# Layer norm, decayed grouped linear attention, LoRA-mixed gate layer, residual add

A Trainium2 kernel in raw Bass, and a series of changes to it. Each change is traced through the code, then its result is given.

Each engine runs its own program inside one block, and semaphores alone order them; `credit` starts many of them at one, so that `after(k)` = k + 2 means item k is done. Every batch opens with a prologue that normalises eight tiles of `x`, builds the LoRA-mixed gate layer and computes the decay rows. Eight groups of eight chunk steps follow, in which PE forms scores, states and projections, and ACT and DVE or Pool split operands into a high part and a remainder for the three matmuls of `mm3`. DVE adds each group's output projection into the eight tiles of `acc`. A closing loop multiplies `acc` by the gate layer, adds `x` on Pool and stores each tile.

## The inputs

The reference program's inputs, by name, type and shape:

~~~text
L0_attn_hidden_states: float32 [2, 1024, 512]
L0_attn_Wq: float32 [4096, 512]
L0_attn_Wk: float32 [1024, 512]
L0_attn_Wv: float32 [1024, 512]
L0_attn_Wo: float32 [512, 4096]
L0_attn_Wg: float32 [4096, 512]
L0_attn_Win: float32 [32, 512]
L0_attn_dt_bias: float32 [32]
L0_attn_A_log_bias: float32 [32]
L0_attn_gnorm_w: float32 [128]
L0_ffn_gate: float32 [8, 16]
L0_ffn_kernel: float32 [512, 512]
L0_ffn_bias: float32 [512]
L0_ffn_lora_A: float32 [16, 32, 512]
L0_ffn_lora_B: float32 [16, 512, 32]
L0_ffn_lora_A_shared: float32 [32, 512]
L0_ffn_lora_B_shared: float32 [512, 32]
~~~

## The kernel

This version passes the check below. Parts that the changes do not touch are left out, as marked.

~~~python
from contextlib import ExitStack
import numpy as np
import concourse.bass as bass
from concourse import mybir
from concourse.alu_op_type import AluOpType as ALU
ACT = mybir.ActivationFunctionType
F32 = mybir.dt.float32
F32R = mybir.dt.float32r
P = 128
BATCH, SEQ, HID = 2, 1024, 512
HEADS, GROUPS, D = 32, 8, 128
R = HEADS // GROUPS
KT = HID // P
C = 128
CH = SEQ // C
UNIT = 512
CU = UNIT // C
STEPS = GROUPS * CH
NLORA, RANK = 16, 32
LB = 4
NT = NLORA * RANK // P
KERN = 4
QGKV, WO = 10, 4
SLABS = QGKV + WO
STREAM = KERN + GROUPS * SLABS
RING = 4
SLOT = [m % RING for m in range(SLABS)]
PER_GROUP = [SLOT.count(r) for r in range(RING)]
USES = [1 + len(range(r, QGKV, RING)) + PER_GROUP[r] * (GROUPS - 1) + 1 for r in range(RING)]
BACK = [2, 2, 6, 6] + [RING] * (SLABS - RING)
LN_EPS = 1e-5
RMS_EPS = 1e-5
G_MIN = -43.0
FILL = -1e30
def after(k):
    return k + 2
def fin_done(k):
    return after(k) + CH
def build(nc, x, wstream, kern, win, lora_a, lora_b, shared_a, shared_b, gate, dt_bias, a_log, gnorm,
          bias, cos_t, sin_t, cos_n, sin_n, consts, out):
    ctx = ExitStack()
    with ctx:
        def sb(name, cols, dt=F32, rows=P):
            return ctx.enter_context(nc.sbuf_tensor(name, [rows, cols], dt))
        def sem(name):
            return ctx.enter_context(nc.semaphore(name))
        gl_dram = nc.dram_tensor("gate_layer", (BATCH * SEQ, HID), F32, kind="Internal").ap()
        cum_dram = nc.dram_tensor("decay_rows", (BATCH * 2 * P, C), F32, kind="Internal").ap()
# ... lines 49 to 96 left out
        pS, pY, pZ, pC, pO, pQ, pG, pK = [
            ctx.enter_context(nc.psum_tensor(n, [P, 512], F32))
# ... lines 99 to 104 left out
        def slab(w, k):
            return w[:, k * 512:(k + 1) * 512]
        def chunk_of(v, s):
            return v[:, s // CU, :, (s % CU) * C:(s % CU + 1) * C]
        def heads(t):
            return t.rearrange("p (h t) -> p h t", h=R)
        ahead_v = ahead[:, :].rearrange("p (k c h) -> p k c h", k=2, c=CH)
        scal_v = scal[:, :].rearrange("p (k c h) -> p k c h", k=2, c=CH)
        NEG, W = range(2)
        DT, CD = range(2)
# ... lines 115 to 135 left out
        SK, SA, SB, SX = QGKV, 8, 4, 2
# ... lines 137 to 158 left out
        pool_names = ("mask", "qsum", "q_lo", "q_decayed", "gated_rms", "y_lo", "silu")
        (g_mask, g_q, g_ql, g_qe, g_t, g_yl, g_silu) = pool_sems = [sem("pool_" + n) for n in pool_names]
        ln_stat, ln_mv, ln_lnv, ln_rstd, ln_xn, ln_tr, ln_xh, ln_xl = [
            sem("ln_" + n) for n in ("stat", "mv", "lnv", "rstd", "xn", "tr", "xh", "xl")]
        p0 = {n: sem("p0_" + n) for n in (
            "win_hi", "win_lo", "shared_hi", "ash_lo", "shared_lo", "mix", "logits", "logits_sb", "logits_t", "a_eff", "b_eff", "ab_hi", "ab_lo",
            "z", "abs", "u", "w", "ln_w", "d", "rd", "lr", "lru", "tiny", "soft", "dt", "exp_a", "g",
            "cum", "cum_sb", "neg_cum", "last", "rows_sb", "chunk_decay", "rest", "exp_rest", "w_state")}
        ax_pe, ax_hi, ax_lo, gl_pe, gl_z, gl_c, gl_e, gl_u, gl_s, gl_g = [
            sem("gl_" + n) for n in ("ax", "ax_hi", "ax_lo", "pe", "z", "clamp", "exp", "ln", "sigm", "gated")]
        fin_m, fin_a = sem("fin_mul"), sem("fin_add")
        block = ctx.enter_context(nc.Block())
        o_late = [(QGKV + h, h) for h in (2, 3)]
        def replaced(s, last):
            if s == 0:
                return [(QGKV + h, h) for h in (0, 1)]
            if 2 <= s < CH - 1 and not last:
                return [(2 * (s - 2) + i, WO + 2 * (s - 2) + i) for i in range(2)]
            return []
        def prologue_order():
            return list(enumerate(first_slabs))
        first_slabs = [0, 1, 8, 9, 2, 3, 4, 5, 6, 7]
        def nth(k):
            return first_slabs.index(k)
        gl_res = [tq, tr]
        gl_pre = [gcb, dec]
        gl_sig = [sg, yw]
        gl_bank = [pQ, pG]
        k_cum = gb[:, 768:1024]
        rest = gb[:, 0:256]
        def a_cat(w):
            return w[:, SA * 512:(SA + 2) * 512].rearrange("p (m r) -> p m r", r=2 * RANK)
        def a_shared(w):
            return a_cat(w)[:, :, RANK:2 * RANK].rearrange("p (k q) r -> p k q r", q=LB)
        def b_shared(w):
            return w[RANK:2 * RANK, SB * 512:(SB + LB) * 512].rearrange("p (q o) -> p q o", q=LB)
        ash_all = ash.unsqueeze(2).to_broadcast([P, KT, LB, RANK])
        bsh_all = bsh.unsqueeze(1).to_broadcast([RANK, LB, HID])
        p0_const = sem("p0_const")
        ones_done = sem("ones_done")
        passed = sem("passed")
        def x_hi(f, act, b, i):
            act.wait_ge(ln_tr, after(b * CH + i))
            f(xh_v[:, :, i * C:(i + 1) * C], [pS, pY][i % 2][:, :].rearrange("p (k t) -> p k t", k=KT), ACT.Copy
              ).then_inc(ln_xh, 1)
        def credit(eng, sems):
            for s_ in sems:
                eng.sem_inc(s_, 1)
        @block.sync
        def _(sp):
            for dst, src in ((cst[:, :], consts[:, 0:4 * P]), (cosT[:, :], cos_t), (sinT[:, :], sin_t),
                             (cosN[:, :], cos_n), (sinN[:, :], sin_n), (gnc[:, :], gnorm)):
                sp.dma_start(dst, src).then_inc(cst_in, 16)
            def tile_back(b, tiles):
                for i in tiles:
                    rows = bass.ds((b * CH + i) * P, P)
                    sp.dma_start(q32[:, i * 512:(i + 1) * 512], gl_dram[rows, :]).then_inc(fin_in[i], 16)
                    sp.dma_start(s32[:, i * 512:(i + 1) * 512], x[rows, :]).then_inc(fin_in[i], 16)
            def decay_rows(c, T, row):
                if c > 0:
                    sp.wait_ge(a_eg, after(T + c - 2))
                    sp.wait_ge(g_mask, after(T + c - 2))
                sp.dma_start(gb[:, (c % 2) * 512:(c % 2 + 1) * 512],
                             cum_rows[bass.ds(row, 1), :].to_broadcast([P, R * C])).then_inc(gb_in[c % 2], 16)
            def slab_load(n, slot, back, src):
                if back:
                    sp.wait_ge(v_wl, after(n - back))
                sp.dma_start(raw[:, slot * 512:(slot + 1) * 512], src).then_inc(raw_in[slot], 16)
            def steps(b, g, last):
                T = b * STEPS + g * CH
                N = b * STREAM + KERN + g * SLABS + QGKV
                row = b * (CH * GROUPS) + g
                for s in range(CH):
                    ms = [m for _, m in (replaced(0, last) + o_late if s == 0 else []) + replaced(s + 1, last)]
                    if s > 0:
                        decay_rows(s + 1, T, row + (s + 1) * GROUPS if s < CH - 1 else row + 1
                                   ) if not (last and s == CH - 1) else None
                    for m in ms:
                        slab_load(N + m, SLOT[m], BACK[m], wstream[bass.ds((g * SLABS + QGKV + m) * P, P), :])
                    if s == 0:
                        decay_rows(1, T, row + GROUPS)
            with sp.Fori(0, BATCH) as b:
                def x_tile(i):
                    sp.wait_ge(fin_m, fin_done(b * CH + i - CH))
                    sp.dma_start(xt[i], x[bass.ds((b * CH + i) * P, P), :]).then_inc(x_in[i], 16)
                for i in range(2):
                    x_tile(i)
                for s_, value in (
                        (v_st, after(b * STEPS - 1)), (pe_cs, after(b * STEPS - 1)),
                        (pe_s, after(b * STEPS - 1)),
                        (fin_a, fin_done(b * CH + CU - 1 - CH)),
                        (out_safe[0], after(b - 1))):
                    sp.wait_ge(s_, value)
                    sp.sem_inc(passed, 1)
                for dst, src in (
                        (bsh, shared_b), (ash, shared_a.rearrange("p (k r) -> p k r", k=KT)),
                        (gateP, gate[bass.ds(b * P, P), :].rearrange("p (t b) -> p t b", t=NT)),
                        (delta, consts[:, 4 * P:4 * P + RANK]),
                        (la, lora_a.rearrange("(t p) i -> p t i", p=P)),
                        (lb, lora_b.rearrange("(t p) o -> p t o", p=P)),
                        (win32, win), (biasB, bias.to_broadcast([P, HID])),
                        (dtbB, dt_bias.to_broadcast([P, HEADS])),
                        (expA, a_log.to_broadcast([P, HEADS]))):
                    sp.dma_start(dst, src).then_inc(lora_in, 16)
                for i in range(2, CH):
                    x_tile(i)
# ... lines 265 to 267 left out
                def gate_layer_out(tiles):
                    for i in tiles:
                        sp.wait_ge(gl_g, after(b * CH + i))
                        sp.dma_start(gl_dram[bass.ds((b * CH + i) * P, P), :], gl_res[i % 2][:, :]
                                     ).then_inc(gl_out[i % 2], 16)
                def first_load(pairs):
                    for m, k in pairs:
                        slab_load(b * STREAM + KERN + m, m % RING, RING, wstream[k * P:(k + 1) * P, :])
                order = prologue_order()
                first_load(order[0:4])
                gate_layer_out(range(CH - 2))
                first_load(order[4:8])
                sp.wait_ge(p0["rows_sb"], b + 1)
                for k in range(2):
                    sp.dma_start(cum_dram[bass.ds((b * 2 + k) * P, P), :], eg[:, k * P:(k + 1) * P]
                                 ).then_inc(cum_out, 16)
                gate_layer_out(range(CH - 2, CH))
                sp.wait_ge(cum_out, (b + 1) * 32)
                sp.sem_inc(passed, 1)
                sp.wait_ge(p0["w_state"], b + 1)
                decay_rows(0, b * STEPS, b * (CH * GROUPS))
                first_load(order[8:10])
                steps(b, 0, False)
                with sp.Fori(1, GROUPS - 1) as g:
                    steps(b, g, False)
                steps(b, GROUPS - 1, True)
                for s_ in gl_out:
                    sp.wait_ge(s_, (b + 1) * (CH // 2 * 16))
                sp.sem_inc(passed, 1)
                for half in range(2):
                    done = after(b * STEPS + STEPS - 1 - (1 - half) * CU)
                    sp.wait_ge(pe_y, done)
                    sp.sem_inc(passed, 1)
                    sp.wait_ge(g_t, done)
                    sp.sem_inc(passed, 1)
                    tile_back(b, range(half * CU, (half + 1) * CU))
            for s_ in out_safe:
                sp.wait_ge(s_, after(BATCH - 1))
        @block.tensor
        def _(pe):
            credit(pe, pe_sems + [ln_tr, ax_pe, gl_pe])
            def mm(o, l, r, start, stop):
                return nc.tensor.matmul(o, l, r, start=start, stop=stop)
            def mm3(o, lh_, ll_, rh_, rl_, start, stop):
                mm(o, lh_, rh_, start, False)
                mm(o, lh_, rl_, False, False)
                return mm(o, ll_, rh_, False, stop)
            def scores(t):
                pe.wait_ge(a_qh, after(t)); pe.wait_ge(g_ql, after(t))
                pe.wait_ge(a_kth, after(t)); pe.wait_ge(v_ktl, after(t))
                pe.wait_ge(v_sf, after(t - 1))
                mm3(pS[:, :], kth[:, :], ktl[:, :], qh[:, :], ql[:, :], True, True).then_inc(pe_s, 1)
            def project(bank, k, usb, h_sem, task):
                for kt in range(KT):
# ... lines 322 to 346 left out
            def key_transpose(c):
                pe.wait_ge(v_k, after(c)); pe.wait_ge(a_v, after(c))
                nc.tensor.transpose(pK[:, 256:384], k32[:, :], ident).then_inc(pe_kt, 1)
            def attention(t, s):
# ... lines 351 to 354 left out
                if s == 0:
                    intra.then_inc(pe_y, 1)
                    return
                pe.wait_ge(g_qe, after(t)); pe.wait_ge(v_st, after(t - 1))
                qe = chunk_of(q_v, s)
                for h in range(R):
# ... lines 361 to 363 left out
            def chunk_state(t):
                pe.wait_ge(a_knh, after(t)); pe.wait_ge(v_knl, after(t))
                pe.wait_ge(a_vsh, after(t)); pe.wait_ge(v_vsl, after(t))
                pe.wait_ge(v_st, after(t - 1))
                mm3(pC[:, :], knh[:, :], knl[:, :], vsh[:, :], vsl[:, :], True, True).then_inc(pe_cs, 1)
            def sum_squares(t):
                pe.wait_ge(a_y2h, after(t)); pe.wait_ge(v_y2l, after(t))
                mm(pZ[:, :], ones_r[:, :], sh[:, :], True, False)
                mm(pZ[:, :], ones_r[:, :], sl[:, :], False, True).then_inc(pe_ss, 1)
            def output(t, n):
                pe.wait_ge(a_yh, after(t)); pe.wait_ge(g_yl, after(t))
                pe.wait_ge(v_acc, after(t - 1))
                for h in range(R):
                    if n is not None:
# ... lines 378 to 384 left out
            def steps(b, g, first, last):
                T = b * STEPS + g * CH
                N = b * STREAM + KERN + g * SLABS + QGKV
                for s in range(CH):
                    t = T + s
                    ahead = not (last and s >= CU)
                    usb = 1 if s < CU else 0
                    scores(t)
                    if ahead:
                        queries(t + CU, s % CU, usb, None if s < CU else N + WO + 2 * (s - CU))
                    if not (last and s == CH - 1):
                        keys_values(t + 1, (s + 1) % CH, N + WO + 9 if s == CH - 1 else None)
                    attention(t, s)
                    if not (first and s == 0):
                        output(t - 1, N if s == 1 else None)
                    sum_squares(t)
                    chunk_state(t)
                    if not (last and s == CH - 1):
                        key_transpose(t + 1)
                    if ahead:
                        gates(t + CU, s % CU, usb, None if s < CU else N + WO + 2 * (s - CU) + 1)
                if last:
                    output(T + CH - 1, None)
            with pe.Fori(0, BATCH) as b:
                pe.wait_ge(cst_in, 6 * 16)
                pe.wait_ge(ones_done, 1)
                def x_transpose(i):
# ... lines 412 to 418 left out
                    last.then_inc(ln_tr, 1)
                def logits(half):
                    if half == 0:
                        pe.wait_ge(p0["win_lo"], b + 1)
                    pe.wait_ge(ln_xl, after(b * CH + half * CU + CU - 1))
                    for kt in range(KT):
                        cols = slice(kt * HEADS, (kt + 1) * HEADS)
# ... lines 426 to 440 left out
                def lora_rows(q):
                    if q == 0:
                        pe.wait_ge(p0["ab_hi"], b + 1); pe.wait_ge(p0["ab_lo"], b + 1)
                        pe.wait_ge(p0["shared_lo"], b + 1)
                    pe.wait_ge(ln_xl, after(b * CH + 2 * q + 1))
                    bank = [pC, pZ][q % 2]
# ... lines 447 to 520 left out
        def _(act):
# ... lines 522 to 525 left out
            def f(o, i, func, **kw):
                return nc.scalar.activation(o, i, func, **kw)
            def w_hi_at(n, slot, loaded, k, scale=1.0):
                act.wait_ge(raw_in[slot], loaded)
                f(slab(wh, k), raw[:, slot * 512:(slot + 1) * 512], ACT.Copy, scale=scale).then_inc(a_wh, 1)
            def w_hi_first(b, base, m, k):
                w_hi_at(base + m, m % RING, 16 * (b * USES[m % RING] + 2 + m // RING), k)
# ... lines 533 to 538 left out
            def state_values(t, s):
                act.wait_ge(a_v, after(t))
                act.wait_ge(pe_cs, after(t - 1))
                for h in range(R):
                    last = f(vsh[:, h * D:(h + 1) * D], v32, ACT.Copy, scale=ahead_v[:, W, s, h:h + 1])
                last.then_inc(a_vsh, 1)
            def scores_hi(t):
                act.wait_ge(v_sf, after(t))
                act.wait_ge(pe_ss, after(t - 1))
                f(sh[:, :], dec[:, :], ACT.Copy).then_inc(a_sh, 1)
            def exp_cum(c, par, T):
                act.wait_ge(gb_in[par % 2], 8 * T + 16 * (par // 2 + 1))
# ... lines 551 to 558 left out
            def q_hi(c, s):
                act.wait_ge(pe_s, after(c - 1))
                f(heads(qh[:, :]), chunk_of(q_v, s), ACT.Copy).then_inc(a_qh, 1)
            def y_square(t):
                act.wait_ge(pe_y, after(t))
# ... lines 564 to 566 left out
            def values(c):
                act.wait_ge(pe_kv, after(c))
                act.wait_ge(v_vsl, after(c - 1))
                act.wait_ge(v_vl, after(c - 1))
                f(kv32[:, :], pK[:, 0:2 * P], ACT.Copy).then_inc(a_v, 1)
            def values_hi(c):
                act.wait_ge(a_v, after(c))
                act.wait_ge(pe_y, after(c - 1))
                f(vh[:, :], v32, ACT.Copy).then_inc(a_vh, 1)
            def keys_hi(c):
                act.wait_ge(v_k, after(c))
                act.wait_ge(pe_cs, after(c - 1))
                f(knh[:, :], k32[:, :], ACT.Copy).then_inc(a_knh, 1)
            def keys_t_hi(c):
                act.wait_ge(pe_kt, after(c))
                act.wait_ge(pe_s, after(c - 1))
                f(kth[:, :], pK[:, 256:384], ACT.Copy).then_inc(a_kth, 1)
            def rms(t):
                act.wait_ge(pe_ss, after(t))
# ... lines 586 to 588 left out
            def y_hi(t):
                act.wait_ge(v_yg, after(t))
                act.wait_ge(pe_o, after(t - 1))
                f(yh[:, :], yw[:, :], ACT.Copy).then_inc(a_yh, 1)
            def sigmoid(pre, sig, sems, k, ready, free):
                e_, u_, s_ = sems
# ... lines 595 to 600 left out
                act.wait_ge(u_, after(k))
                f(sig[:, :], sig[:, :], ACT.Exp, scale=-1.0).then_inc(s_, 1)
            def gate_sigmoid(p):
                sigmoid(gcb, sg, (a_e, a_u, a_sg), p, v_gc, (g_silu, p - 1))
            def steps(b, g, last):
                T = b * STEPS + g * CH
                N = b * STREAM + KERN + g * SLABS + QGKV
                for s in range(CH):
                    t = T + s
                    new = replaced(s, last)
                    nxt = not (last and s == CH - 1)
                    scores_hi(t)
                    if not (last and s > CU):
                        gate_sigmoid(t + CU - 1)
                    if nxt:
                        exp_cum(t + 1, s + 1, T)
                    if nxt:
                        if s == CH - 1:
                            act.wait_ge(v_neg, after(b * GROUPS + g + 1))
                        decay(t + 1, (s + 1) % CH)
                        if s % CU < CU - 1:
                            q_hi(t + 1, (s + 1) % CH)
                        values(t + 1)
                    y_square(t)
                    if nxt:
                        values_hi(t + 1)
                        if s % CU == CU - 1:
                            act.wait_ge(g_q, after(t + CU))
                            q_hi(t + 1, (s + 1) % CH)
                    if new:
                        if s == 0:
                            act.wait_ge(pe_oh, after(T - 1))
                        elif s == CH - 2:
                            act.wait_ge(pe_kv, after(t + 1))
                        else:
                            act.wait_ge(pe_g, after(t + CU - 2))
                        for k, m in new:
                            w_hi(b, g, N, m, k)
                    rms(t)
                    if nxt:
                        keys_t_hi(t + 1)
                        keys_hi(t + 1)
                        state_values(t + 1, (s + 1) % CH)
                    y_hi(t)
                    if s == 0:
                        act.wait_ge(pe_o, after(T - 1))
                        for k, m in o_late:
                            w_hi(b, g, N, m, k)
            with act.Fori(0, BATCH) as b:
# ... lines 650 to 652 left out
                def tile_rstd(i):
                    n = b * CH + i
                    act.wait_ge(ln_mv, after(n))
                    f(rstd[:, i % 2:i % 2 + 1], mv[:, i % 2, 1:2], ACT.Ln, bias=eps_ln).then_inc(ln_lnv, 1)
                    act.wait_ge(ln_lnv, after(n))
                    f(rstd[:, i % 2:i % 2 + 1], rstd[:, i % 2:i % 2 + 1], ACT.Exp, scale=-0.5).then_inc(ln_rstd, 1)
                def tile_sigmoid(i):
                    n = b * CH + i
                    sigmoid(gl_pre[i % 2], gl_sig[i % 2], (gl_e, gl_u, gl_s), n, gl_c,
                            (gl_g, n - 2) if i >= 2 else None)
                def rows_hi(q):
                    act.wait_ge(ax_pe, after(b * LB + q))
                    f(wh[0:64, SX * 512 + q * 256:SX * 512 + (q + 1) * 256], [pC, pZ][q % 2][0:64, 0:256],
                      ACT.Copy).then_inc(ax_hi, 1)
                tile_rstd(0)
                tile_rstd(1)
                x_hi(f, act, b, 0)
                act.wait_ge(lora_in, (b + 1) * 160)
                f(a_shared(wh), ash_all, ACT.Copy)
                f(b_shared(wh), bsh_all, ACT.Copy).then_inc(p0["shared_hi"], 1)
                f(knh[:, :], win32, ACT.Copy).then_inc(p0["win_hi"], 1)
                tile_rstd(2)
                x_hi(f, act, b, 1)
                act.wait_ge(p0["a_eff"], b + 1)
                f(a_cat(wh)[:, :, 0:RANK], pQ[:, :].rearrange("p (m r) -> p m r", r=RANK), ACT.Copy)
                act.wait_ge(p0["b_eff"], b + 1)
                for q in range(LB):
                    last = f(wh[0:RANK, (SB + q) * 512:(SB + q + 1) * 512], pG[q * RANK:(q + 1) * RANK, :],
                             ACT.Copy)
                last.then_inc(p0["ab_hi"], 1)
                tile_rstd(3)
                x_hi(f, act, b, 2)
# ... lines 685 to 696 left out
                rows_hi(1)
                tile_rstd(7)
                x_hi(f, act, b, 6)
                tile_sigmoid(2)
                x_hi(f, act, b, 7)
                order = prologue_order()
                for m, k in order[0:2]:
                    w_hi_first(b, base, m, k)
                tile_sigmoid(3)
                rows_hi(2)
                tile_sigmoid(4)
                act.wait_ge(p0["logits"], 2 * b + 2)
                act.wait_ge(out_safe[1], after(b - 1))
                act.sem_inc(passed, 1)
                for half in range(2):
                    last = f(dtT[half], [pO, pK][half][0:HEADS, :], ACT.Copy)
                last.then_inc(p0["logits_sb"], 1)
                tile_sigmoid(5)
                rows_hi(3)
                for m, k in order[2:4]:
                    w_hi_first(b, base, m, k)
                act.wait_ge(p0["z"], b + 1)
                f(soft[1], soft[0], ACT.Abs).then_inc(p0["abs"], 1)
                act.wait_ge(p0["abs"], b + 1)
                f(eg[:, 0:256], soft[1], ACT.Exp, scale=-1.0).then_inc(p0["u"], 1)
                f(expA, expA, ACT.Exp).then_inc(p0["exp_a"], 1)
# ... lines 723 to 725 left out
                act.wait_ge(p0["cum"], b + 1)
                f(k_cum, pC[:, 0:256], ACT.Copy).then_inc(p0["cum_sb"], 1)
                tile_sigmoid(7)
                for m, k in order[4:6]:
                    w_hi_first(b, base, m, k)
                act.wait_ge(p0["last"], b + 1)
                f(eg[:, 0:256], pS[:, 0:256], ACT.Copy).then_inc(p0["rows_sb"], 1)
                f(cd_all, pY[:, 0:256], ACT.Exp).then_inc(p0["chunk_decay"], 1)
                act.wait_ge(p0["g"], b + 1)
# ... lines 735 to 759 left out
        def _(dve):
# ... lines 761 to 764 left out
            def minus(o, whole, hi):
                return tt(o, whole, hi.bitcast(F32), ALU.subtract)
            def w_lo(n, slot, k, scale=None):
                dve.wait_ge(a_wh, after(n))
                src = raw[:, slot * 512:(slot + 1) * 512]
                if scale is None:
                    minus(slab(wl, k), src, slab(wh, k)).then_inc(v_wl, 1)
                else:
                    stt(out=slab(wl, k), in0=src, scalar=scale, in1=slab(wh, k).bitcast(F32),
                        op0=ALU.mult, op1=ALU.subtract).then_inc(v_wl, 1)
            def decayed_scores(t, s):
                dve.wait_ge(pe_s, after(t)); dve.wait_ge(a_dec, after(t))
                for h in range(R):
                    c = slice(h * C, (h + 1) * C)
# ... lines 779 to 788 left out
            def scores_lo(t):
                dve.wait_ge(a_sh, after(t)); dve.wait_ge(v_sf, after(t))
                minus(sl[:, :], dec[:, :], sh[:, :]).then_inc(v_sl, 1)
# ... lines 792 to 798 left out
            def accumulate(t, c, first):
                dve.wait_ge(pe_o, after(t)); dve.wait_ge(v_acc, after(t - 1))
                a = acc[:, c * 512:(c + 1) * 512]
                if first:
                    nc.vector.tensor_copy(a, pO[:, :]).then_inc(v_acc, 1)
                else:
                    tt(a, pO[:, :], a, ALU.add).then_inc(v_acc, 1)
            def key_rope(c, cc):
                dve.wait_ge(a_v, after(c))
# ... lines 808 to 815 left out
            def values_lo(c):
                dve.wait_ge(a_v, after(c)); dve.wait_ge(a_vh, after(c))
                minus(vl[:, :], v32, vh[:, :]).then_inc(v_vl, 1)
            def keys_lo(c):
                dve.wait_ge(a_knh, after(c))
                minus(knl[:, :], k32[:, :], knh[:, :]).then_inc(v_knl, 1)
            def keys_t_lo(c):
                dve.wait_ge(a_kth, after(c))
                minus(ktl[:, :], pK[:, 256:384], kth[:, :]).then_inc(v_ktl, 1)
            def state(t, s):
                dve.wait_ge(pe_cs, after(t)); dve.wait_ge(v_st, after(t - 1))
                if s == 0:
                    nc.vector.tensor_copy(st32[:, :], pC[:, :]).then_inc(v_st, 1)
                    return
                for h in range(R):
                    c = slice(h * D, (h + 1) * D)
                    last = stt(out=st32[:, c], in0=st32[:, c], scalar=scal_v[:, CD, s, h:h + 1], in1=pC[:, c],
                               op0=ALU.mult, op1=ALU.add)
                last.then_inc(v_st, 1)
            def gated(t):
                dve.wait_ge(g_t, after(t))
                tt(yw[:, :], pY[:, :], yw[:, :], ALU.mult).then_inc(v_yg, 1)
# ... lines 838 to 847 left out
            def steps(b, g, first, last):
                T = b * STEPS + g * CH
                N = b * STREAM + KERN + g * SLABS + QGKV
                for s in range(CH):
                    t = T + s
                    if s == 0:
                        dve.wait_ge(v_st, after(t - 1))
                        scalars(scal, 2, b, g, v_scal)
                    new = replaced(s, last)
                    nxt = not (last and s == CH - 1)
                    decayed_scores(t, s)
                    state_values_lo(t, s)
                    scores_lo(t)
                    if s == CH - 1 and not last:
                        dve.wait_ge(a_dec, after(t)); dve.wait_ge(v_vsl, after(t))
                        scalars(ahead, 0, b, g + 1, v_neg)
                    if s == 1:
                        for k, m in o_late:
                            w_lo(N + m, SLOT[m], k, gnc[:, 0:1])
                    if not (last and s >= CU):
                        rope(t + CU, 1 if s < CU else 0)
                    if nxt:
                        key_rope(t + 1, (s + 1) % CH)
                    dve.wait_ge(a_y2, after(t)); dve.wait_ge(a_y2h, after(t))
                    minus(sl[:, :], yw[:, :], sh[:, :]).then_inc(v_y2l, 1)
                    if nxt:
                        values_lo(t + 1)
                    for k, m in new:
                        w_lo(N + m, SLOT[m], k, gnc[:, 0:1] if m < WO else None)
                    if not (first and s == 0):
                        accumulate(t - 1, (s - 1) % CH, first)
                    state(t, s)
                    if nxt:
                        keys_t_lo(t + 1)
                        keys_lo(t + 1)
                    gated(t)
                    if not (last and s >= CU):
                        gate_clamp(t + CU)
            nc.vector.memset(eps_ln, LN_EPS)
            nc.vector.memset(eps_rms, RMS_EPS).then_inc(p0_const, 1)
            with dve.Fori(0, BATCH) as b:
# ... lines 889 to 903 left out
                def normalise(i):
# ... lines 905 to 909 left out
                    nc.vector.tensor_scalar(xn[i % 2], xt[i], mv[:, i % 2, 0:1], rstd[:, i % 2:i % 2 + 1],
                                            ALU.subtract, ALU.mult).then_inc(ln_xn, 1)
                def rows_lo(q):
                    dve.wait_ge(ax_hi, after(b * LB + q))
                    c = slice(SX * 512 + q * 256, SX * 512 + (q + 1) * 256)
                    minus(wl[0:64, c], [pC, pZ][q % 2][0:64, 0:256], wh[0:64, c]).then_inc(ax_lo, 1)
                def pre_silu(i):
                    n = b * CH + i
                    dve.wait_ge(gl_pe, after(n))
                    if i >= 2:
                        dve.wait_ge(gl_g, after(n - 2))
                    tt(gl_pre[i % 2][:, :], gl_bank[i % 2][:, :], biasB, ALU.add).then_inc(gl_z, 1)
                    dve.wait_ge(gl_z, after(n))
# ... lines 923 to 983 left out
                tt(z.rearrange("p (c h) -> p c h", c=CH), pO[:, 0:256].rearrange("p (c h) -> p c h", c=CH),
                   dtbB.unsqueeze(1).to_broadcast([P, CH, HEADS]), ALU.add).then_inc(p0["z"], 1)
                rows_lo(3)
                for m_, k in order[2:4]:
# ... lines 988 to 1016 left out
                dve.wait_ge(p0["last"], b + 1); dve.wait_ge(p0["chunk_decay"], b + 1)
                tt(rest, pY[:, 0:256], k_cum, ALU.subtract).then_inc(p0["rest"], 1)
                key_rope(P0, 0)
                values_lo(P0)
                dve.wait_ge(p0["exp_rest"], b + 1)
                tt(w_all, rest, dt, ALU.mult).then_inc(p0["w_state"], 1)
                dve.wait_ge(p0["neg_cum"], b + 1); dve.wait_ge(p0["w_state"], b + 1)
                dve.wait_ge(p0["chunk_decay"], b + 1)
                dve.wait_ge(a_dec, after(P0 - 1)); dve.wait_ge(v_vsl, after(P0 - 1))
# ... lines 1026 to 1029 left out
                for s_ in gl_out:
                    dve.wait_ge(s_, (b + 1) * (CH // 2 * 16))
                rope(P0, 0)
                gate_clamp(P0)
# ... lines 1034 to 1037 left out
                gate_clamp(P0 + 1)
                rope(P0 + 2, 0)
                gate_clamp(P0 + 2)
                rope(P0 + 3, 0)
                gate_clamp(P0 + 3)
                steps(b, 0, True, False)
                with dve.Fori(1, GROUPS - 1) as g:
                    steps(b, g, False, False)
                steps(b, GROUPS - 1, False, True)
                for i in range(CH):
                    if i == CH - 1:
                        accumulate(b * STEPS + STEPS - 1, i, False)
                    dve.wait_ge(v_acc, after((b + 1) * STEPS - CH + i))
                    dve.wait_ge(fin_in[i], (b + 1) * 32)
                    q = q32[:, i * 512:(i + 1) * 512]
                    tt(q, acc[:, i * 512:(i + 1) * 512], q, ALU.mult).then_inc(fin_m, 1)
        @block.gpsimd
        def _(pool):
            credit(pool, pool_sems + [gl_g] + out_safe)
            pool.sem_inc(fin_a, 1 + CH)
            tt = nc.gpsimd.tensor_tensor
            def mask(c, par, T):
                pool.wait_ge(gb_in[par % 2], 8 * T + 16 * (par // 2 + 1))
                pool.wait_ge(a_sh, after(c - 1)); pool.wait_ge(v_sl, after(c - 1))
                pool.sem_inc(passed, 1)
                nc.gpsimd.affine_select(
                    out=dec[:, :], in_=gb[:, (par % 2) * 512:(par % 2 + 1) * 512], compare_op=ALU.is_ge,
                    fill=FILL, base=0, pattern=[[0, R], [1, C]], channel_multiplier=-1).then_inc(g_mask, 1)
            def q_sum(p, par, h):
                pool.wait_ge(v_rope, after(p))
                tt(q_v[:, par, h, :], tq[:, :], tr[:, :], ALU.add).then_inc(g_q, 1)
            def q_lo(c, s):
                pool.wait_ge(a_qh, after(c))
                pool.wait_ge(pe_s, after(c - 1))
                tt(heads(ql[:, :]), chunk_of(q_v, s), heads(qh[:, :]).bitcast(F32), ALU.subtract
                   ).then_inc(g_ql, 1)
# ... lines 1074 to 1080 left out
            def y_lo(t):
                pool.wait_ge(a_yh, after(t))
                pool.wait_ge(v_yg, after(t)); pool.wait_ge(pe_o, after(t - 1))
                tt(yl[:, :], yw[:, :], yh[:, :].bitcast(F32), ALU.subtract).then_inc(g_yl, 1)
            def silu(p, par, h):
                pool.wait_ge(a_sg, after(p))
                tt(s_v[:, par, h, :], gcb[:, :], sg[:, :], ALU.mult).then_inc(g_silu, 1)
            def steps(b, g, last):
                T = b * STEPS + g * CH
                for s in range(CH):
                    t = T + s
                    ahead = not (last and s >= CU)
                    par = 1 if s < CU else 0
                    nxt = not (last and s == CH - 1)
                    if nxt:
                        mask(t + 1, s + 1, T)
                    if not (last and s > CU):
                        silu(t + CU - 1, 1 if 0 < s <= CU else 0, (s - 1) % CU)
                    if ahead:
                        pool.wait_ge(pe_y, after(t - 1))
                        q_sum(t + CU, par, s % CU)
                    if nxt:
                        q_lo(t + 1, (s + 1) % CH)
                        q_decayed(t + 1, (s + 1) % CH)
                    if s % CU == 0:
                        pool.wait_ge(g_silu, after(t + CU - 1))
                    gated_rms(t, s)
                    y_lo(t)
            with pool.Fori(0, BATCH) as b:
                pool.wait_ge(p0["shared_hi"], b + 1)
                tt(a_shared(wl), ash_all, a_shared(wh).bitcast(F32), ALU.subtract).then_inc(p0["ash_lo"], 1)
                pool.wait_ge(p0["ash_lo"], b + 1)
                tt(b_shared(wl), bsh_all, b_shared(wh).bitcast(F32), ALU.subtract
                   ).then_inc(p0["shared_lo"], 1)
                for i in range(CH):
                    n = b * CH + i
                    pool.wait_ge(gl_s, after(n))
                    pool.wait_ge(gl_c, after(n))
                    if i >= 2:
                        pool.wait_ge(gl_out[i % 2], b * (CH // 2 * 16) + i // 2 * 16)
                    tt(gl_res[i % 2][:, :], gl_pre[i % 2][:, :], gl_sig[i % 2][:, :], ALU.mult).then_inc(gl_g, 1)
                P0 = b * STEPS
                pool.wait_ge(gl_s, after(b * CH + CH - 1))
                mask(P0, 0, P0)
                for s_ in out_safe:
                    pool.wait_ge(s_, after(b - 1))
                    pool.sem_inc(passed, 1)
                for h in range(R):
                    q_sum(P0 + h, 0, h)
                    if h == R - 1:
                        q_lo(P0, 0)
                        q_decayed(P0, 0)
                    else:
                        silu(P0 + h, 0, h)
                steps(b, 0, False)
                with pool.Fori(1, GROUPS - 1) as g:
                    steps(b, g, False)
                steps(b, GROUPS - 1, True)
                for i in range(CH):
                    n = b * CH + i
                    pool.wait_ge(fin_m, fin_done(n))
                    q = q32[:, i * 512:(i + 1) * 512]
                    tt(q, q, s32[:, i * 512:(i + 1) * 512], ALU.add).then_inc(fin_a, 1)
                    pool.wait_ge(fin_a, fin_done(n))
                    pool.dma_start(out[bass.ds((b * CH + i) * P, P), :], q).then_inc(out_out[i // CU], 16)
                    if i in (CH - 3, CH - 1):
                        half = i // (CH - 1)
                        pool.wait_ge(out_out[half], (b + 1) * (CU * 16))
                        pool.sem_inc(out_safe[half], 1)
def kernel(**inputs):
    import concourse.bacc as bacc
    from concourse.bass_utils import run_bass_kernel_spmd as run
    f32 = np.float32
    a = {k.replace("L0_attn_", "").replace("L0_ffn_", "f_"): np.asarray(v) for k, v in inputs.items()}
    def by_head(w):
        return w.reshape(-1, R if w.shape[0] == HEADS * D else 1, D, KT, P).transpose(0, 1, 4, 3, 2)
    wq, wg = by_head(a["Wq"]), by_head(a["Wg"])
    wk, wv = by_head(a["Wk"])[:, 0], by_head(a["Wv"])[:, 0]
    kv = np.stack([wk, wv], axis=3).reshape(GROUPS, P, 2, 512).transpose(0, 2, 1, 3)
    qg = np.stack([wq, wg], axis=2).reshape(GROUPS, 2 * R, P, 512)
    wo = a["Wo"].T.reshape(GROUPS, R, P, HID)
    stream = np.concatenate([qg, kv, wo], axis=1).reshape(GROUPS * SLABS * P, 512)
    inv = (1.0 / np.power(f32(10000.0), np.arange(0, D, 2, dtype=f32) / f32(D))).astype(f32)
    ang = np.arange(SEQ, dtype=f32)[:, None] * inv
    cos, sin = np.cos(ang.astype(np.float64)).astype(f32), np.sin(ang.astype(np.float64)).astype(f32)
    cos_t = np.concatenate([cos, cos], axis=1).T
    sin_t = np.concatenate([sin, -sin], axis=1).T
    cos_n = cos.reshape(CH, C, 64).transpose(1, 0, 2).reshape(C, CH * 64)
    sin_n = np.concatenate([-sin, sin], axis=1).reshape(CH, C, P).transpose(1, 0, 2).reshape(C, CH * P)
    i = np.arange(P)
    consts = np.concatenate([np.eye(P), i[:, None] <= i[None, :], np.repeat((i == P - 1)[:, None], P, 1),
                             np.ones((P, P)), (i % RANK)[:, None] == np.arange(RANK)], axis=1).astype(f32)
    arrays = {
        "x": a["hidden_states"].reshape(BATCH * SEQ, HID),
        "wstream": stream,
        "kern": a["f_kernel"],
        "win": a["Win"].reshape(HEADS, KT, P).transpose(2, 1, 0).reshape(P, KT * HEADS),
        "lora_a": a["f_lora_A"].reshape(NLORA * RANK, HID),
        "lora_b": a["f_lora_B"].transpose(0, 2, 1).reshape(NLORA * RANK, HID),
        "shared_a": a["f_lora_A_shared"].reshape(RANK, KT, P).transpose(2, 1, 0).reshape(P, KT * RANK),
        "shared_b": a["f_lora_B_shared"].T,
        "gate": np.repeat(a["f_gate"].reshape(BATCH, LB, NT, P // RANK).transpose(0, 3, 2, 1), RANK, axis=1
                          ).reshape(BATCH * P, NT * LB),
        "dt_bias": a["dt_bias"].reshape(1, HEADS),
        "a_log": a["A_log_bias"].reshape(1, HEADS),
        "gnorm": a["gnorm_w"].reshape(P, 1),
        "bias": a["f_bias"].reshape(1, HID),
        "cos_t": cos_t, "sin_t": sin_t, "cos_n": cos_n, "sin_n": sin_n, "consts": consts,
    }
    nc = bacc.Bacc("TRN2", target_bir_lowering=False, num_devices=1)
    args, maps = [], {}
    for name, v in arrays.items():
        maps[name] = np.ascontiguousarray(v)
        args.append(nc.dram_tensor(name, maps[name].shape, F32, kind="ExternalInput").ap())
    out = nc.dram_tensor("out", (BATCH * SEQ, HID), F32, kind="ExternalOutput").ap()
    build(nc, *args, out)
    r = run(nc, [maps], core_ids=[0])
    return r.results[0]["out"].reshape(BATCH, SEQ, HID)
~~~

## The check

Each version is built for the chip and then run in the instruction-level simulator with its race detector on. The run must end, and the outputs must be finite and agree with the reference within bounds. A version can fail by a data race (a PSUM bank conflict among them), a semaphore race, a deadlock, NaN or inf, wrong values, a read of memory that it has not written, or a refusal by the build. The simulator fills memory that was never written with NaN and refuses most reads of bytes that still belong to an earlier tile.

## Change 1, to the kernel above

~~~diff
--- before.py
+++ after.py
@@ -668,8 +668,12 @@
                 tile_rstd(1)
                 x_hi(f, act, b, 0)
                 act.wait_ge(lora_in, (b + 1) * 160)
-                f(a_shared(wh), ash_all, ACT.Copy)
-                f(b_shared(wh), bsh_all, ACT.Copy).then_inc(p0["shared_hi"], 1)
+                for kt in range(KT):
+                    f(a_cat(wh)[:, kt * LB:(kt + 1) * LB, RANK:2 * RANK],
+                      ash[:, kt, :].unsqueeze(1).to_broadcast([P, LB, RANK]), ACT.Copy)
+                for q in range(LB):
+                    last = f(wh[RANK:2 * RANK, (SB + q) * 512:(SB + q + 1) * 512], bsh, ACT.Copy)
+                last.then_inc(p0["shared_hi"], 1)
                 f(knh[:, :], win32, ACT.Copy).then_inc(p0["win_hi"], 1)
                 tile_rstd(2)
                 x_hi(f, act, b, 1)
@@ -706,8 +710,6 @@
                 rows_hi(2)
                 tile_sigmoid(4)
                 act.wait_ge(p0["logits"], 2 * b + 2)
-                act.wait_ge(out_safe[1], after(b - 1))
-                act.sem_inc(passed, 1)
                 for half in range(2):
                     last = f(dtT[half], [pO, pK][half][0:HEADS, :], ACT.Copy)
                 last.then_inc(p0["logits_sb"], 1)
~~~

The change splits the two broadcast copies that fill the shared parts of `wh` into loops of smaller copies and removes ACT's wait on `out_safe[1]` ahead of the `dtT` copies. Two things are to be checked: whether the split copies fill the same elements of `wh` before `shared_hi` is counted, and whether the previous batch's output DMAs have finished with the bytes of `dtT` before ACT writes them.

`a_cat(wh)` has 16 blocks of 64 columns, and `a_shared` put `ash[:, k, :]` into columns 32 to 63 of block k * 4 + q. The new loop writes blocks `kt * LB:(kt + 1) * LB` from `ash[:, kt, :]`: four copies of four blocks, the same 16 with the same values. Four copies of `bsh` fill the same four runs of 512 columns on partitions 32 to 63. ACT's queue is strict FIFO and the single `shared_hi` increment sits on the last copy, so Pool's wait for `b + 1` covers all eight.

Output tiles 4 to 7 each add 16 to `out_out[1]`. Pool ends batch b - 1 at i = 7 by waiting for the full b × 64, and only then issues batch b's subtraction that raises `shared_lo`. PE waits for that in `lora_rows(0)`. ACT's `rows_hi(2)`, which stands ahead of the `dtT` copies, waits for `ax_pe` at `after(b * LB + 2)`, PE's third count of the batch. The chain puts the DMAs' reads before ACT's writes.

Verdict: it passes the check.

Result: the version passed the check.

## Change 2, to the kernel above

~~~diff
--- before.py
+++ after.py
@@ -1047,7 +1047,7 @@
                 for i in range(CH):
                     if i == CH - 1:
                         accumulate(b * STEPS + STEPS - 1, i, False)
-                    dve.wait_ge(v_acc, after((b + 1) * STEPS - CH + i))
+                        dve.wait_ge(v_acc, after(b * STEPS + STEPS - 1))
                     dve.wait_ge(fin_in[i], (b + 1) * 32)
                     q = q32[:, i * 512:(i + 1) * 512]
                     tt(q, acc[:, i * 512:(i + 1) * 512], q, ALU.mult).then_inc(fin_m, 1)
~~~

The change moves DVE's closing wait on `v_acc` into the `i == CH - 1` branch, so the other tiles wait only on `fin_in[i]` before their multiply. Two things are to be checked: whether the `acc` tile `CH - 2`, written in the last step, is complete before its multiply reads it, and whether the remaining waits on `v_acc` order every other `acc` tile before its multiply.

In the last group, step s = 7 calls `accumulate(t - 1, (s - 1) % CH, first)`, which adds `pO` into `acc` tile 6. Four operations of `state`, one of `gated` and the multiplies of tiles 0 to 5 follow on DVE. Tile 6's multiply waits only for `fin_in[6]`, which counts SP's loads into `q32` and `s32`; SP issues those after `pe_y` and `g_t`, not after `v_acc`. The Trainium skill, "VectorE: DVE Perf Modes", says that DVE's DRAIN does not make a same-engine read after write safe, so program order does not count.

Tile 7's accumulate is followed by the moved wait. Tiles 0 to 5 are covered by the wait inside step 7's accumulate, for `v_acc` at `after(T + 5)`. The next wait, for `after(T + 6)`, stands in the accumulate at i = 7, behind tile 6's multiply. Tile 6's read thus races with its write. That page found one intervening DVE operation enough to remove stale data, and eleven lie here, so a chip may well read the right data; the simulator's rule is broken all the same.

Verdict: it fails with a data race.

Result: the version failed with a data race.

~~~text
RaceCondition: Single-core race (core 0)
READ(acc) without proper synchronization with prior op WRITE(acc) which is DVE instruction #1908, but this READ is only synchronized with DVE instructions through #1907.
Prior Instruction I-7146 : DVE TensorTensor wait:S[dve_acc]>=R[DVE_tmp_6851] out=[dt.float32@acc_set+3072:[[4096, 128], [1, 512]]] in=[dt.float32@pO_set:[[512, 128], [1, 512]], dt.float32@acc_set+3072:[[4096, 128], [1, 512]]] op=AluOpType.add  update:S[dve_acc]++1
Current Instruction I-7170 : DVE TensorTensor wait:S[fin_in6]>=R[DVE_tmp_7155] out=[dt.float32@q32_set+3072:[[4096, 128], [1, 512]]] in=[dt.float32@acc_set+3072:[[4096, 128], [1, 512]], dt.float32@q32_set+3072:[[4096, 128], [1, 512]]] op=AluOpType.mult  update:S[fin_mul]++1
~~~

## Change 3, on top of change 1

~~~diff
--- before.py
+++ after.py
@@ -188,12 +188,6 @@
         rest = gb[:, 0:256]
         def a_cat(w):
             return w[:, SA * 512:(SA + 2) * 512].rearrange("p (m r) -> p m r", r=2 * RANK)
-        def a_shared(w):
-            return a_cat(w)[:, :, RANK:2 * RANK].rearrange("p (k q) r -> p k q r", q=LB)
-        def b_shared(w):
-            return w[RANK:2 * RANK, SB * 512:(SB + LB) * 512].rearrange("p (q o) -> p q o", q=LB)
-        ash_all = ash.unsqueeze(2).to_broadcast([P, KT, LB, RANK])
-        bsh_all = bsh.unsqueeze(1).to_broadcast([RANK, LB, HID])
         p0_const = sem("p0_const")
         ones_done = sem("ones_done")
         passed = sem("passed")
@@ -243,13 +237,12 @@
                     sp.dma_start(xt[i], x[bass.ds((b * CH + i) * P, P), :]).then_inc(x_in[i], 16)
                 for i in range(2):
                     x_tile(i)
-                for s_, value in (
-                        (v_st, after(b * STEPS - 1)), (pe_cs, after(b * STEPS - 1)),
-                        (pe_s, after(b * STEPS - 1)),
-                        (fin_a, fin_done(b * CH + CU - 1 - CH)),
-                        (out_safe[0], after(b - 1))):
-                    sp.wait_ge(s_, value)
-                    sp.sem_inc(passed, 1)
+                sp.wait_ge(v_st, after(b * STEPS - 1))
+                sp.wait_ge(pe_cs, after(b * STEPS - 1))
+                sp.wait_ge(pe_s, after(b * STEPS - 1))
+                sp.wait_ge(fin_a, fin_done(b * CH + CU - 1 - CH))
+                sp.wait_ge(out_out[0], b * (CU * 16) + 1)
+                sp.sem_inc(passed, 1)
                 for dst, src in (
                         (bsh, shared_b), (ash, shared_a.rearrange("p (k r) -> p k r", k=KT)),
                         (gateP, gate[bass.ds(b * P, P), :].rearrange("p (t b) -> p t b", t=NT)),
@@ -283,8 +276,6 @@
                                  ).then_inc(cum_out, 16)
                 gate_layer_out(range(CH - 2, CH))
                 sp.wait_ge(cum_out, (b + 1) * 32)
-                sp.sem_inc(passed, 1)
-                sp.wait_ge(p0["w_state"], b + 1)
                 decay_rows(0, b * STEPS, b * (CH * GROUPS))
                 first_load(order[8:10])
                 steps(b, 0, False)
@@ -301,8 +292,8 @@
                     sp.wait_ge(g_t, done)
                     sp.sem_inc(passed, 1)
                     tile_back(b, range(half * CU, (half + 1) * CU))
-            for s_ in out_safe:
-                sp.wait_ge(s_, after(BATCH - 1))
+            for s_ in out_out:
+                sp.wait_ge(s_, BATCH * CU * 16 + 1)
         @block.tensor
         def _(pe):
             credit(pe, pe_sems + [ln_tr, ax_pe, gl_pe])
@@ -710,6 +701,8 @@
                 rows_hi(2)
                 tile_sigmoid(4)
                 act.wait_ge(p0["logits"], 2 * b + 2)
+                act.wait_ge(out_out[1], b * (CU * 16) + 1)
+                act.sem_inc(passed, 1)
                 for half in range(2):
                     last = f(dtT[half], [pO, pK][half][0:HEADS, :], ACT.Copy)
                 last.then_inc(p0["logits_sb"], 1)
@@ -1049,13 +1042,13 @@
                 for i in range(CH):
                     if i == CH - 1:
                         accumulate(b * STEPS + STEPS - 1, i, False)
-                    dve.wait_ge(v_acc, after((b + 1) * STEPS - CH + i))
+                        dve.wait_ge(v_acc, after(b * STEPS + STEPS - 1))
                     dve.wait_ge(fin_in[i], (b + 1) * 32)
                     q = q32[:, i * 512:(i + 1) * 512]
                     tt(q, acc[:, i * 512:(i + 1) * 512], q, ALU.mult).then_inc(fin_m, 1)
         @block.gpsimd
         def _(pool):
-            credit(pool, pool_sems + [gl_g] + out_safe)
+            credit(pool, pool_sems + [gl_g] + out_out)
             pool.sem_inc(fin_a, 1 + CH)
             tt = nc.gpsimd.tensor_tensor
             def mask(c, par, T):
@@ -1110,10 +1103,14 @@
                     y_lo(t)
             with pool.Fori(0, BATCH) as b:
                 pool.wait_ge(p0["shared_hi"], b + 1)
-                tt(a_shared(wl), ash_all, a_shared(wh).bitcast(F32), ALU.subtract).then_inc(p0["ash_lo"], 1)
-                pool.wait_ge(p0["ash_lo"], b + 1)
-                tt(b_shared(wl), bsh_all, b_shared(wh).bitcast(F32), ALU.subtract
-                   ).then_inc(p0["shared_lo"], 1)
+                for kt in range(KT):
+                    m = slice(kt * LB, (kt + 1) * LB)
+                    tt(a_cat(wl)[:, m, RANK:2 * RANK], ash[:, kt, :].unsqueeze(1).to_broadcast([P, LB, RANK]),
+                       a_cat(wh)[:, m, RANK:2 * RANK].bitcast(F32), ALU.subtract)
+                for q in range(LB):
+                    c = slice((SB + q) * 512, (SB + q + 1) * 512)
+                    last = tt(wl[RANK:2 * RANK, c], bsh, wh[RANK:2 * RANK, c].bitcast(F32), ALU.subtract)
+                last.then_inc(p0["shared_lo"], 1)
                 for i in range(CH):
                     n = b * CH + i
                     pool.wait_ge(gl_s, after(n))
@@ -1124,8 +1121,8 @@
                 P0 = b * STEPS
                 pool.wait_ge(gl_s, after(b * CH + CH - 1))
                 mask(P0, 0, P0)
-                for s_ in out_safe:
-                    pool.wait_ge(s_, after(b - 1))
+                for s_ in out_out:
+                    pool.wait_ge(s_, b * (CU * 16) + 1)
                     pool.sem_inc(passed, 1)
                 for h in range(R):
                     q_sum(P0 + h, 0, h)
@@ -1145,10 +1142,6 @@
                     tt(q, q, s32[:, i * 512:(i + 1) * 512], ALU.add).then_inc(fin_a, 1)
                     pool.wait_ge(fin_a, fin_done(n))
                     pool.dma_start(out[bass.ds((b * CH + i) * P, P), :], q).then_inc(out_out[i // CU], 16)
-                    if i in (CH - 3, CH - 1):
-                        half = i // (CH - 1)
-                        pool.wait_ge(out_out[half], (b + 1) * (CU * 16))
-                        pool.sem_inc(out_safe[half], 1)
 def kernel(**inputs):
     import concourse.bacc as bacc
     from concourse.bass_utils import run_bass_kernel_spmd as run
~~~

The change replaces `out_safe` with waits on `out_out`, which starts with a credit of one, splits the pool's shared subtractions, and drops several waits, among them SP's on `w_state`. Two things are to be checked: whether all uses of `rest` in `gb` end before `decay_rows(0, ...)` overwrites it, and whether `out_out` reaching `b * (CU * 16) + 1` means every earlier output DMA of that half has landed.

`rest` is `gb[:, 0:256]`, and `decay_rows(0, ...)` writes `gb[:, 0:512]` with no wait of its own. DVE writes `rest` after `chunk_decay` and reads it for `w_state`, while SP's remaining waits, on `rows_sb`, `gl_g` and `cum_out`, need nothing past ACT's `rows_sb`. That load races. In `out_out`, a credit of 1 plus 4 × 16 a batch makes b × 64 + 1 the most that earlier batches can give.

An earlier fault lies in Pool's first work of batch 0. The `a_cat` subtractions span 128 partitions, where Q7 core 2 takes 32 to 47. The next one, q = 0, reads `wh[RANK:2 * RANK, c]`, partitions 32 to 63; the race detector counts its cores from its own first partition, so core 0 takes 32 to 47. The Trainium skill, "GPSIMD Engine Reference", says that consecutive Pool instructions are no barrier between cores, and the wait on `ash_lo` is gone. Core 0 can read partitions that core 2 is still reading, a race that can corrupt data. The `rest` overwrite and the closing loop's lost `v_acc` wait for tile `CH - 2` come later.

Verdict: it fails with a data race.

Result: the version failed with a data race.

~~~text
RaceCondition: Serialization hazard (Pool instruction with Q7 core 2 reading SBUF partitions 32-47 then Pool instruction with Q7 core 0 reading SBUF partitions 32-47): the earlier instruction is Pool instruction #9 and engine Pool is only synchronized with Pool instructions through #4 when the current instruction issues; two Q7 cores both reading, or both writing, the same 16 SBUF partitions at the same time can corrupt data and hang the Pool engine (seen on trn2 hardware). Make the Pool engine wait for the earlier instruction's completion before it issues the current one.
Earlier instruction:
I-7203 :  PL TensorTensor out=[dt.float32r@wl_set+4896:[[7168, 128], [64, 4], [1, 32]]] in=[dt.float32@kv32_set+96:[[256, 128], [0, 4], [1, 32]], dt.float32@wh_set+4896:[[7168, 128], [64, 4], [1, 32]]] op=AluOpType.subtract 
Current instruction:
[cut]
~~~
